# A change to a kernel

A Trainium2 kernel in raw Bass. Each change is traced through the code before it is run; then its result is given, and at the end why.

## The inputs

From the reference program:

~~~python
kernel_name = 'mk_adj_resnorm_d1_adj_1024_13214b'
_drawn_inputs = setup_inputs
def setup_inputs(seed: int = 0):
    np.random.seed(seed)
    _w = jnp.asarray
    def _rec_inputs():
        import jax
        import jax.numpy as jnp
        _gk = jax.random.key(seed)
        x = -0.000125 + 0.9999 * jax.random.normal(jax.random.fold_in(_gk, 1), (16, 1024, 1024), jnp.float32)
        _a = jax.random.bernoulli(jax.random.fold_in(_gk, 2), 0.03125, (16, 1024, 1024))
        _a = jnp.logical_or(_a, jnp.swapaxes(_a, -1, -2))
        _a = jnp.logical_or(_a, jnp.eye(1024, dtype=bool))
        _af = _a.astype(jnp.float32)
        _af = _af * jax.random.uniform(jax.random.fold_in(_gk, 3), (16, 1024, 1024), jnp.float32, 0.05, 0.999994)
        adj = _af
        return x, adj
    x, adj = _rec_inputs()
    def _L0_gnn_setup():
        import jax, jax.numpy as jnp
        import numpy as np
        B, N, H, E = (64, 512, 1024, 4)
        BN_EPS = 1e-05
        key = jax.random.key(seed)
        ks = jax.random.split(key, 6)
        x = jax.random.normal(ks[0], (B, N, H), dtype=jnp.float32)
        adj = jax.random.uniform(ks[1], (B, N, N), dtype=jnp.float32)
        stdv = 1.0 / np.sqrt(H)
        expert_w = jax.random.uniform(ks[2], (E, H, H), minval=-stdv, maxval=stdv, dtype=jnp.float32)
        r_std = 1.0 / np.sqrt(H)
        router_w = jax.random.uniform(ks[3], (H, E), minval=-r_std, maxval=r_std, dtype=jnp.float32)
        router_b = jax.random.uniform(ks[4], (E,), minval=-r_std, maxval=r_std, dtype=jnp.float32)
        bn_gamma = jnp.ones((E, H), dtype=jnp.float32)
        bn_beta = jnp.zeros((E, H), dtype=jnp.float32)
        return {'x': x, 'adj': adj, 'router_w': router_w, 'router_b': router_b, 'expert_w': expert_w, 'bn_gamma': bn_gamma, 'bn_beta': bn_beta}
    _L0_gnn_all = _L0_gnn_setup()
    _L0_gnn_in = {k: v for k, v in _L0_gnn_all.items() if k in ('router_w', 'router_b', 'expert_w', 'bn_gamma', 'bn_beta', )}
    del _L0_gnn_all
    return {
        "x": x,
        "adj": adj,
        "L0_gnn_router_w": _L0_gnn_in["router_w"],
        "L0_gnn_router_b": _L0_gnn_in["router_b"],
        "L0_gnn_expert_w": _L0_gnn_in["expert_w"],
        "L0_gnn_bn_gamma": _L0_gnn_in["bn_gamma"],
        "L0_gnn_bn_beta": _L0_gnn_in["bn_beta"],
    }
def setup_inputs(seed=0):
    import zlib
    import numpy as np
    out = dict(_drawn_inputs(seed))
    spreads = {'L0_gnn_bn_gamma': (1.0, 0.2), 'L0_gnn_bn_beta': (0.0, 0.1)}
    factors = {}
    for name, (base, spread) in spreads.items():
        noise = np.random.default_rng([zlib.crc32(name.encode()), seed]).standard_normal(out[name].shape)
        drawn = base * np.exp(spread * noise) if base else spread * noise
        out[name] = jnp.asarray(drawn.astype(out[name].dtype))
    for name, factor in factors.items():
        out[name] = (out[name] * factor).astype(out[name].dtype)
    return out
~~~

## The kernel

This version passes the check below. Parts that the changes do not touch are left out, as marked.

~~~python
import math
from contextlib import ExitStack
import concourse.bass as bass
from concourse import mybir
F32 = mybir.dt.float32
F32R = mybir.dt.float32r
BF16 = mybir.dt.bfloat16
U32 = mybir.dt.uint32
ALU = mybir.AluOpType
ACT = mybir.ActivationFunctionType
AX_X = mybir.AxisListType.X
P = 128
BANK = 512
BN_EPS = 1e-5
LN_EPS = 1e-5
STEPS = 7
RUNS = 2
ALL = RUNS * STEPS
def graph_layer(nc, x, adj, router_w, router_b, expert_w, bn_gamma, bn_beta, y):
    B, N, H = x.shape
    E = router_w.shape[1]
    K = expert_w.shape[2]
    C = H // P
    HALF = N // 2
    HC = C // 2
    assert N == H == K and C == 8 and E == 4 and HALF == BANK
    SCORES = 8
    GB = 2 * E * C
    QUADRANT = 32
    QUADS = P // QUADRANT
    RAWS = 2
    adj_blocks = adj.rearrange("b (c i r) (j m) -> b c j r i m", i=QUADS, r=QUADRANT, j=QUADS)
    x_rows = x.rearrange("b (c p) (i h) -> b c p i h", p=P, i=2)
    x_blocks = x.rearrange("b (p j c) (i h) -> b i j p c h", p=P, j=2, i=2)
    w_blocks = expert_w.rearrange("e (j t p) (i k) -> e i j p t k", j=2, p=P, i=2)
    outT_blocks = nc.dram_tensor("outT_scratch", (B, 2, 2, P, HC * HALF), F32, kind="Internal").ap()
    TILES = HALF // P
    x_pairs = x.rearrange("b (j p t) h -> (b j) p (t h)", t=2, p=P)
    y_pairs = y.rearrange("b (j p t) h -> (b j) p (t h)", t=2, p=P)
    with ExitStack() as whole:
        def sem(name):
            return whole.enter_context(nc.semaphore(name))
        def sb(name, shape, dt=F32):
            return whole.enter_context(nc.sbuf_tensor(name, shape, dt))
        KB = 1024
        at = -(-nc.sbuf_base // 32) * 32
        sb("region", [P, (200 * KB + at - nc.sbuf_base) // 4])
        ADJ, LSRC, ZT, SR, TR, OUT, RAW = (at + n * 32 * KB for n in range(7))
        def place(name, shape, offset, dt=F32):
            return nc.alloc_sbuf_tensor_at(name, shape, dt, offset=offset)
        adjT = place("adjT", [P, C, N], ADJ)
        L = [place(f"l{n}", [P, HC, HALF], LSRC + n * 8 * KB) for n in range(4)]
        zT = place("zT", [P, 4, HC, HALF], ZT)
        out = place("out", [P, 4, HC, HALF], OUT)
        s_hi = [place(f"s_hi{q}", [P, 2, HALF], SR + q * 8 * KB, F32R) for q in range(4)]
        s_lo = [place(f"s_lo{q}", [P, 2, HALF], SR + q * 8 * KB + 4 * KB, F32R) for q in range(4)]
        s_sum = [place(f"s_sum{q}", [P, 2, HALF], SR + q * 8 * KB + 4 * KB) for q in range(4)]
        t_hi = [place(f"t_hi{q}", [P, 2, HALF], TR + q * 8 * KB, F32R) for q in range(4)]
        t_lo = [place(f"t_lo{q}", [P, 2, HALF], TR + q * 8 * KB + 4 * KB, F32R) for q in range(4)]
        t_sum = [place(f"t_sum{q}", [P, 2, HALF], TR + q * 8 * KB + 4 * KB) for q in range(4)]
        adj_raw = [place(f"adj_raw{i}", [P, QUADS, N // QUADS], RAW + i * 4 * KB) for i in range(RAWS)]
        adj_first = [place(f"adj_first{c}", [P, N], ZT + c * 4 * KB) for c in range(C)]
        def quarter(tile, i, j, u=None):
            first, last = (0, HC) if u is None else (2 * u, 2 * u + 2)
            if tile is adjT:
                return tile[:, i * HC + first:i * HC + last, j * HALF:(j + 1) * HALF]
            return tile[:, 2 * i + j, first:last, :]
        def whole_block(tile, i, j):
            return quarter(tile, i, j).rearrange("p c n -> p (c n)")
        def part(tile, u):
            return tile[:, 2 * u:2 * u + 2, :]
        SLOTS = 6
        out_pieces = [(quarter(zT, 0, 1), quarter(zT, 0, 0)), (quarter(zT, 1, 0), quarter(zT, 1, 1))]
        out_pieces += [[place(f"out_piece{o}_{i}", [P, HC, HALF], o + i * 8 * KB)[:] for i in range(2)]
                       for o in (SR, TR)]
        out_pieces += [(quarter(out, 0, j), quarter(out, 1, j)) for j in range(2)]
        X_AT = ((LSRC, LSRC + 16 * KB), (LSRC + 24 * KB, LSRC + 8 * KB), (SR + 16 * KB, SR + 24 * KB),
                (TR + 16 * KB, TR + 24 * KB), (ADJ, ADJ + 8 * KB), (ADJ + 16 * KB, ADJ + 24 * KB))
        x_pieces = [[place(f"x_piece{s}_{h}", [P, 2, H], o) for h, o in enumerate(pair)] for s, pair in enumerate(X_AT)]
        bn_scratch = place("bn_scratch", [P, BANK], RAW)
        last_junk = [place(f"last_junk{c}", [P, HALF], RAW + 2 * KB + c * KB, BF16) for c in range(HC)]
        ones = sb("ones", [P, P])
        ident = sb("ident", [P, P])
        sums = sb("sums", [P, B, C, 3])
        junk = sb("junk", [P, 2, HALF], BF16)
        scale, shift = sb("scale", [P, B, C]), sb("shift", [P, B, C])
        choice = sb("choice", [1, B])
        choice_all = sb("choice_all", [P, B])
        gb_rows = place("gb_rows", [GB, P], RAW)
        minus_half = sb("minus_half", [P, E, C])
        r_w = sb("r_w", [P, SCORES, H // QUADRANT])
        r_b = sb("r_b", [1, SCORES])
        quadrant_sums = sb("quadrant_sums", [P, H // QUADRANT])
        shares = sb("shares", [P, SCORES])
        scores, score_sums = sb("scores", [1, SCORES]), sb("score_sums", [1, SCORES])
        best = sb("best", [1, 8])
        best_at = sb("best_at", [1, 8], U32)
        is_expert = sb("is_expert", [P, E, B])
        per_count = sb("per_count", [P, E])
        small_at = [RAW + 6 * KB]
        def small(name, shape):
            size = 4 * math.prod(shape[1:])
            small_at[0] += -(-size // 32) * 32
            return place(name, shape, small_at[0] - -(-size // 32) * 32)
        by_expert_of = small("by_expert_of", [P, 4, E, C])
        totals, gamma_beta = by_expert_of[:, 0:2], by_expert_of[:, 2:4]
# ... lines 107 to 116 left out
        ln_minus_mean, ln_var_eps, ln_scale, ln_shift = ([ln_mean_etc[:, k, s, :] for s in range(SLOTS)] for k in range(4))
        assert small_at[0] <= RAW + 8 * KB
        acc = [whole.enter_context(nc.psum_tensor(f"acc{i}", [P, HC, BANK], F32)) for i in range(2)]
        tile_ps = [acc[t // 2][:, 2 * (t % 2):2 * (t % 2) + 2, :].rearrange("p a b -> p (a b)") for t in range(4)]
        p_gb = acc[0][:, 0, 0:GB]
        p_choice = acc[0][:, HC - 1, 0:B]
        def sums_of(b, c, k):
            if isinstance(b, int) and b == B - 1:
                return last_sums[:, 0, c, k:k + 1]
            return sums[:, bass.ds(b, 1), c, k:k + 1].rearrange("p a b -> p (a b)")
        L11, L12, L21, L22 = L
        xs = quarter(out, 0, 1)
        first_lanes = [xs[:, 0:2, :], xs[:, 2:4, :], quarter(out, 0, 0, 0), quarter(out, 0, 0, 1)]
        r_w_rows = quarter(out, 1, 0)[:, 0, 0:QUADRANT * E]
        const_ready = sem("const_ready")
        carried = sem("carried")
# ... lines 133 to 145 left out
        scores_read, chosen, choice_noted, choice_spread = (sem(n) for n in (
            "scores_read", "chosen", "choice_noted", "choice_spread"))
        out_stored = [sem(f"out_stored{n}") for n in range(4)]
        squared = sem("squared")
        bn_steps, bn_var, bn_inverse, bn_ready = (sem(n) for n in ("bn_steps", "bn_var", "bn_inverse", "bn_ready"))
        out_in = [sem(f"out_in{s}") for s in range(SLOTS)]
        x_in, y_stored = ([[sem(f"{n}{s}_{h}") for h in range(2)] for s in range(SLOTS)] for n in ("x_in", "y_stored"))
        last_banks, last_copied = sem("last_banks"), sem("last_copied")
# ... lines 154 to 156 left out
        def pairs_after(b, j, u):
            return b * (2 * ALL) + (2 * j + u + 1)
        def splits_after(b, j, u, stationary_only=False):
            return b * (4 * ALL) + (4 * j + 2 * u + (1 if stationary_only else 2))
        def combined_after(b, j, n):
            return b * 32 + (j // STEPS * 16 + n)
        ACT_FIRST, DVE_FIRST = 5, 3
        def act_evac_after(b, run, n):
            return b * 10 + (ACT_FIRST + 5 * run + n)
        def dve_evac_after(b, run, n):
            return b * 6 + (DVE_FIRST + 3 * run + n)
        def l_landed(b, run):
            return b * 32 + (16 if run == 0 else 32)
        LAST_SQUARES = 3 * HC
        LOW, HIGH = slice(0, HC), slice(HC, C)
        CYCLES = 2 * (B - 1) // SLOTS
        def load_x_block(queue, n, b):
            queue.dma_start(L[n][:], x_blocks[b, n // 2, n % 2]).then_inc(l_in[n], 16)
        def load_first_adj(queue, c):
            queue.dma_start(adj_first[c][:], adj[0, c * P:(c + 1) * P, :]).then_inc(adj_first_in[c], 16)
        def flip_tile(c):
            return tile_ps[c if c < HC else 2 + c % 2]
        def flipped(c):
            return flip_tile(c).rearrange("p (c n) -> p c n", c=C)
        def store_rows(queue, pair, s, h):
            queue.dma_start(y_pairs[pair], x_pieces[s][h][:].rearrange("p t h -> p (t h)")).then_inc(y_stored[s][h], 16)
        with nc.Block() as block:
            @block.sync
            def _(sp):
                def load_adj(tile, src, landed):
                    for j in range(QUADS):
                        sp.dma_start(tile[j * QUADRANT:(j + 1) * QUADRANT], src[j]).then_inc(landed, 16)
                def load_x(n, b):
                    load_x_block(sp, n, b)
# ... lines 191 to 201 left out
                def load_next_adj(b, c):
                    sp.wait_ge(adj_turned, b * C + (C + c - 1))
                    load_adj(adj_raw[c % RAWS], adj_blocks[b + 1, c], adj_in[c % RAWS])
                def load_experts(b):
                    sp.wait_ge(chosen, b + 1)
                    sp.sem_inc(carried, 1)
                    e = sp.value_load(best_at[0:1, 0:1], min_val=0, max_val=E - 1)
                    for n, step in ((0, 3), (2, 4), (3, 5), (1, 6)):
                        sp.wait_ge(lo_ready, splits_after(b, step, 1))
                        sp.dma_start(L[n][:], w_blocks[e, n // 2, n % 2]).then_inc(l_in[n], 16)
                def load_next_x(b, n, step):
                    sp.wait_ge(lo_ready, splits_after(b, STEPS + step, 1))
                    load_x(n, b + 1)
                with sp.Fori(0, B - 1) as b:
                    for c in range(RAWS):
                        load_next_adj(b, c)
                    load_experts(b)
                    load_next_x(b, 0, 3)
                    load_next_adj(b, 2)
                    load_next_x(b, 2, 4)
                    load_next_adj(b, 3)
                    load_next_adj(b, 4)
                    load_next_x(b, 3, 5)
                    load_next_adj(b, 5)
                    load_next_adj(b, 6)
                    load_next_x(b, 1, 6)
                    load_next_adj(b, 7)
                last = B - 1
                load_experts(last)
                for n, table in enumerate((bn_gamma, bn_beta)):
                    sp.dma_start(gb_rows[n * E * C:(n + 1) * E * C, :],
                                 table.rearrange("e (c p) -> (e c) p", p=P)).then_inc(gb_in, 16)
                def load_out(graph, j, s, i):
                    sp.dma_start(out_pieces[s][i].rearrange("p c n -> p (c n)"), outT_blocks[graph, i, j]).then_inc(out_in[s], 16)
                def load_rows(pair, s, h):
                    sp.dma_start(x_pieces[s][h][:].rearrange("p t h -> p (t h)"), x_pairs[pair]).then_inc(x_in[s][h], 16)
                sp.wait_ge(lo_ready, splits_after(last, 6, 1))
                for j in range(2):
                    for h in range(2):
                        load_rows(4 * last + 2 * j + h, 4 + j, h)
                for n in range(4):
                    sp.wait_ge(out_stored[n], 16 * B)
                for s, h, step in ((0, 0, 3), (0, 1, 4), (1, 0, 5), (1, 1, 6)):
                    sp.wait_ge(lo_ready, splits_after(last, STEPS + step, 1))
                    load_out(0, s, s, h)
                    load_rows(2 * s + h, s, h)
                sp.wait_ge(pairs_done, pairs_after(last, ALL - 2, 1))
                for s in (2, 3):
                    for i in range(2):
                        load_out(1, s % 2, s, i)
                sp.wait_ge(pairs_done, pairs_after(last, ALL - 1, 1))
                for s in (2, 3):
                    for h in range(2):
                        load_rows(2 * s + h, s, h)
                for s in (4, 5):
                    sp.wait_ge(tile_turned, (s - 3) * TILES)
                    for i in range(2):
                        load_out(2, s % 2, s, i)
                    for h in range(2):
                        sp.wait_ge(y_stored[s][h], 16)
                        load_rows(2 * s + h, s, h)
                with sp.Fori(0, CYCLES - 1) as i:
                    for s in range(SLOTS):
                        sp.wait_ge(tile_turned, i * (SLOTS * TILES) + (2 + s + 1) * TILES)
                        for n in range(2):
                            load_out(i * 3 + (3 + s // 2), s % 2, s, n)
                        for h in range(2):
                            sp.wait_ge(y_stored[s][h], i * 16 + (32 if s > 3 else 16))
                            load_rows(i * (2 * SLOTS) + (2 * SLOTS + 2 * s + h), s, h)
                i = CYCLES - 1
                for s in range(SLOTS):
                    for h in range(2):
                        sp.wait_ge(y_ready, (i * SLOTS + 2 + s) * 2 + (h + 1))
                        store_rows(sp, i * 2 * SLOTS + 2 * s + h, s, h)
            @block.gpsimd
            def _(pool):
                pool.memset(ones[:], 1.0).then_inc(const_ready, 1)
                pool.memset(ident[:], 0.0).then_inc(const_ready, 1)
                pool.wait_ge(const_ready, 2)
                pool.affine_select(out=ident[:], in_=ident[:], compare_op=ALU.not_equal, fill=1.0, base=0,
                                   pattern=[[-1, P]], channel_multiplier=1).then_inc(const_ready, 1)
                pool.memset(minus_half[:], -0.5).then_inc(const_ready, 1)
                def sum_rows(b, c, into, landed):
                    if landed is not None:
                        pool.wait_ge(x_summed, landed)
                        pool.sem_inc(carried, 1)
                        pool.dma_start(into, x_rows[b, c], accum_op=ALU.add).then_inc(x_summed, 16)
                    else:
                        pool.dma_start(into, x_rows[b, c]).then_inc(x_summed, 16)
                pool.wait_ge(l_in[3], 16)
                for c in range(C):
                    sum_rows(0, c, first_lanes[c % 4], 64 if c >= 4 else None)
                def score(b):
                    pool.wait_ge(shares_ready, b + 1)
                    pool.sem_inc(carried, 1)
                    pool.tensor_reduce(score_sums[:], shares[:], mybir.AxisListType.C, ALU.add).then_inc(scored, 1)
                score(0)
                with pool.Fori(0, B - 1) as b:
                    pool.wait_ge(out_stored[1], b * 16 + 16)
                    pool.wait_ge(squared, b * C + 1)
                    pool.sem_inc(carried, 1)
                    for c in range(C):
                        sum_rows(b + 1, c, xs[:, 0:2, :], b * 128 + (128 + 16 * c) if c else None)
                    score(b + 1)
                pool.wait_ge(const_ready, 4)
                pool.wait_ge(bn_var, 1)
                pool.tensor_tensor(var, var, minus_half[:], ALU.pow).then_inc(bn_inverse, 1)
                for n, half in ((2, HIGH), (3, LOW)):
                    pool.wait_ge(bn_var, n)
                    pool.tensor_tensor(of_last[:, 1, half], of_last[:, 1, half], minus_half[:, 0, half],
                                       ALU.pow).then_inc(bn_inverse, 1)
                def scale_and_shift(n, s, h):
                    two = slice(2 * h, 2 * h + 2)
                    pool.wait_ge(ln_var, n * 2 + (h + 1))
                    pool.tensor_tensor(ln_scale[s][:, two], ln_var_eps[s][:, two], minus_half[:, 0, 0:2],
                                       ALU.pow).then_inc(ln_scaled, 1)
                    pool.wait_ge(ln_scaled, n * 2 + (h + 1))
                    pool.tensor_tensor(ln_shift[s][:, two], ln_minus_mean[s][:, two], ln_scale[s][:, two],
                                       ALU.mult).then_inc(ln_ready, 1)
# ... lines 321 to 328 left out
            def _(pe):
                def pair(bank_set, step, u, banks=None):
                    q = (2 * step + u) % 4
                    first, close = step % STEPS in (0, 1, 3) and u == 0, u == 1
                    for t in range(2):
                        for i in range(HC):
                            rows = slice(i * P, (i + 1) * P)
                            for n, (st, mv) in enumerate(((s_hi, t_hi), (s_hi, t_lo), (s_lo, t_hi))):
                                last = pe.matmul(acc[bank_set][:, i, :], st[q][:, t, rows], mv[q][:, t, :],
                                                 start=(first and t == 0 and n == 0),
                                                 stop=(close and t == 1 and n == 2), skip_group_check=True)
                            if banks is not None and t == 1 and i < HC - 1:
                                last.then_inc(banks, 1)
                    last.then_inc(pairs_done, 1)
                def run_of(b, run, before_pair=None):
                    for s in range(STEPS):
# ... lines 345 to 353 left out
                        for u in range(2):
                            if before_pair is not None:
                                before_pair(s, u)
                            pe.wait_ge(lo_ready, splits_after(b, run * STEPS + s, u))
                            ends = isinstance(b, int) and (b, run, s, u) == (B - 1, 1, STEPS - 1, 1)
                            pair(bank_set, run * STEPS + s, u, last_banks if ends else None)
                def spread_choice(s, u):
                    if (s, u) == (2, 1):
                        pe.wait_ge(choice_noted, B + 1)
                        pe.wait_ge(gb_in, 32)
                        pe.wait_ge(dve_evac, dve_evac_after(B - 1, 1, 1))
                        pe.matmul(p_choice, ones[0:1, :], choice[:], start=True, stop=True)
                        pe.transpose(p_gb, gb_rows[:], ident[0:GB, 0:GB]).then_inc(choice_spread, 1)
                    if (s, u) == (3, 0):
                        pe.wait_ge(bn_steps, 2)
                def flip(c):
                    rows = adj_first[c][:].rearrange("n (p c) -> n c p", c=C)
                    pe.wait_ge(adj_first_in[c], 16)
                    if HC <= c < HC + 2:
                        pe.wait_ge(adj_turned, c - 1)
                    if c >= HC + 2:
                        pe.wait_ge(late_turned, c - HC - 1)
                    for m in range(C):
                        last = pe.transpose(flip_tile(c)[:, m * P:(m + 1) * P], rows[:, m, :], ident[:])
                    last.then_inc(adj_flipped, 1)
                def flip_late(s, u):
                    if (s, u) == (0, 1):
                        flip(C - 2)
                        flip(C - 1)
                    if (s, u) == (1, 0):
                        pe.wait_ge(late_turned, HC)
# ... lines 385 to 394 left out
                def turn_unit(n, s):
                    first = n if isinstance(n, int) else 2
                    for t in range(TILES):
                        pe.wait_ge(tile_added, n * TILES + (t + 1))
                        for c in range(C):
                            if first == 0 and t % 2 == 0 and c == 0:
                                pe.wait_ge(relu_done, t // 2 + 2)
                            if first == 1 and t == 0 and c == 0:
                                pe.wait_ge(relu_done, 5)
                            if first > 1 and t == 0 and c % HC == 0:
                                pe.wait_ge(relu_done, n * 2 + (c // HC + 2))
                            by_tile = out_pieces[s][c // HC].rearrange("p c (h n t) -> p c h t n", h=2, t=2)
                            last = pe.transpose(tile_ps[t][:, c * P:(c + 1) * P], by_tile[:, c % HC, t // 2, t % 2, :],
                                                ident[:])
# ... lines 409 to 415 left out
            def _(act):
# ... lines 417 to 422 left out
                act.sem_inc(squared, 1)
                for s in out_stored:
                    act.sem_inc(s, 16)
                def prepare(b, j, u):
                    b, j = b + j // ALL, j % ALL
                    run, s = divmod(j, STEPS)
                    q = (2 * j + u) % 4
                    r = zT if run else adjT
                    if s == 0 and isinstance(b, int) and b == 0 and j == 0 and u == 0:
                        act.wait_ge(x_first_in, 16)
                    elif s == 0:
                        act.wait_ge(l_in[0], l_landed(b, run))
                    elif s == 1:
                        act.wait_ge(l_in[1], l_landed(b, run))
                    elif s == 2:
                        act.wait_ge(combined, combined_after(b, j, 4 + 5 * u + 2))
                    elif s in (3, 4):
                        act.wait_ge(combined, combined_after(b, j, 2 * u + s - 2))
                    elif s == 5:
                        act.wait_ge(combined, combined_after(b, j, 2 * u + 2))
                    else:
                        act.wait_ge(combined, combined_after(b, j, 4 + 5 * u + 4))
                    if s != 2 and not (isinstance(b, int) and b == 0 and j < 2):
                        act.wait_ge(pairs_done, pairs_after(b, j - 2, u))
                    source = (part(L11, u), part(L12, u), s_sum[q][:], part(L11, u), part(L21, u), part(L22, u),
                              part(L12, u))[s]
                    act.activation(s_hi[q][:], source, ACT.Copy).then_inc(hi_ready, 1)
                    if s == 0:
                        if run:
                            act.wait_ge(dve_evac, dve_evac_after(b, 0, 1))
                        else:
                            act.wait_ge(adj_turned, b * C + HC)
                    elif s == 1:
                        if run:
                            act.wait_ge(dve_evac, dve_evac_after(b, 0, 3))
                    elif s == 2:
                        act.wait_ge(combined, combined_after(b, j, 4 + 5 * u + 3))
                    elif s == 3:
                        act.wait_ge(combined, combined_after(b, j, 14 + u + 1))
                    elif s == 4:
                        act.wait_ge(combined, combined_after(b, j, 4 + 5 * u + 1))
                    elif s == 5:
                        act.wait_ge(combined, combined_after(b, j, 4 + 5 * u + 5))
                    source = (quarter(r, 0, 0, u), quarter(r, 1, 0, u), t_sum[q][:], quarter(r, 0, 1, u),
                              quarter(r, 0, 0, u), quarter(r, 1, 0, u), quarter(r, 1, 1, u))[s]
                    act.activation(t_hi[q][:], source, ACT.Copy).then_inc(hi_ready, 1)
                def evacuate(b, j):
                    run, s = divmod(j, STEPS)
                    if s not in (0, 2, 3, 4, 6):
                        return
                    dest = out if run else zT
                    i2, j2 = {0: (0, 0), 2: (1, 0), 3: (1, 1), 4: (0, 1), 6: (0, 1)}[s]
                    if run and s != 6:
                        act.wait_ge(out_stored[2 * i2 + j2], b * 16 + 16)
                        if s == 4:
                            act.wait_ge(shares_ready, min(b + 2, B) if isinstance(b, int) else b + 2)
                    if s == 6:
                        act.wait_ge(dve_evac, dve_evac_after(b, run, 2))
                    by_bank = isinstance(b, int) and (b, j) == (B - 1, ALL - 1)
                    if not by_bank:
                        act.wait_ge(pairs_done, pairs_after(b, j, 1))
                    if run and s == 6:
                        act.sem_inc(carried, 1)
                        for c in range(HC):
                            if by_bank and c < HC - 1:
                                act.wait_ge(last_banks, c + 1)
                            elif by_bank:
                                act.wait_ge(pairs_done, pairs_after(b, j, 1))
                            last = act.activation(quarter(out, 0, 1)[:, c, :], acc[(run + s) % 2][:, c, :], ACT.Copy,
                                                  accum_out=sums_of(b, c, 1))
                            if isinstance(b, int) and c < HC - 1:
                                last.then_inc(last_copied, 1)
                        last.then_inc(act_evac, 1)
                        return
                    act.activation(quarter(dest, i2, j2), acc[(run + s) % 2][:], ACT.Copy).then_inc(act_evac, 1)
                def square(b, n):
                    act.wait_ge(squared, b * C + (n + 1))
                    act.sem_inc(carried, 1)
                    c = (n + HC) % C
                    i, row = divmod(c, HC)
                    act.activation(junk[:], out[:, 2 * i:2 * i + 2, row, :], ACT.Square,
                                   accum_out=sums_of(b, c, 2)).then_inc(squared, 1)
                def square_last(n, i, j):
                    for c in range(HC):
                        act.wait_ge(squared, (B - 1) * C + (n * HC + c + 1))
                        act.activation(junk[:, 0, :], quarter(out, i, j)[:, c, :], ACT.Square,
                                       accum_out=last_sums[:, 1, i * HC + c, j:j + 1]).then_inc(squared, 1)
                def store(b, half):
                    for j2 in range(2):
                        n = 2 * half + j2
                        act.dma_start(outT_blocks[b, half, j2], whole_block(out, half, j2)).then_inc(out_stored[n], 16)
                def step(b, j):
                    evacuate(b, j)
                    prepare(b, j + 2, 1)
                    if j == ALL - 1:
                        act.wait_ge(dve_evac, dve_evac_after(b, 1, 3))
                        square(b, 0)
                    elif j < 3 and not isinstance(b, int):
                        square(b - 1, 2 * j + 2)
                    prepare(b, j + 3, 0)
                    if j == STEPS + 5:
                        act.wait_ge(dve_evac, dve_evac_after(b, 1, 3))
                        store(b, 1)
                    if j == ALL - 1:
                        square(b, 1)
                        act.wait_ge(act_evac, act_evac_after(b, 1, 5))
                        store(b, 0)
                    elif j < 3 and not isinstance(b, int):
                        square(b - 1, 2 * j + 3)
                def take_flipped(c):
                    act.wait_ge(adj_flipped, c + 1)
                    act.activation(adjT[:, :, c * P:(c + 1) * P], flipped(c), ACT.Copy).then_inc(late_turned, 1)
                for j, c in ((0, HC), (1, HC + 2)):
                    prepare(0, j, 0)
                    prepare(0, j, 1)
                    take_flipped(c)
                    take_flipped(c + 1)
                prepare(0, 2, 0)
                for j in range(STEPS):
                    step(0, j)
                with act.Fori(0, B - 1) as b:
                    for j in range(STEPS, ALL):
                        step(b, j)
                    for j in range(STEPS):
                        step(b + 1, j)
                last = B - 1
                for j in range(STEPS, ALL):
                    evacuate(last, j)
                    if j + 2 < ALL:
                        prepare(last, j + 2, 1)
                    if j + 3 < ALL:
                        prepare(last, j + 3, 0)
                    for n, (done_at, i, j2) in enumerate(((STEPS + 2, 0, 0), (STEPS + 4, 1, 1), (STEPS + 5, 1, 0))):
                        if j == done_at:
                            act.wait_ge(dve_evac, dve_evac_after(last, 1, n + 1))
                            square_last(n, i, j2)
                def relu(piece, cols, scales, shifts):
                    for c in range(HC):
                        last = act.activation(piece[:, c, cols], piece[:, c, cols], ACT.Relu,
                                              bias=shifts[:, c:c + 1], scale=scales[:, c:c + 1])
                    return last
                def relu_last(s, i, cols=slice(0, HALF)):
                    chunks = slice(i * HC, (i + 1) * HC)
                    return relu(out_pieces[s][i], cols, last_scale[:, chunks], last_shift[:, chunks])
                def relu_piece(i, s, n):
                    if n == 0:
                        act.wait_ge(out_in[s], i * 32 + 32)
                        act.sem_inc(carried, 1)
                    graph, chunks = i * 3 + s // 2, slice(n * HC, (n + 1) * HC)
                    relu(out_pieces[s][n], slice(0, HALF), scale[:, graph, chunks],
                         shift[:, graph, chunks]).then_inc(relu_done, 1)
                def normalise(n, s, h):
                    act.wait_ge(ln_ready, n * 2 + (h + 1))
                    for t in range(2):
                        row = x_pieces[s][h][:, t, :]
                        last = act.activation(row, row, ACT.Identity, bias=ln_shift[s][:, 2 * h + t:2 * h + t + 1],
                                              scale=ln_scale[s][:, 2 * h + t:2 * h + t + 1])
                    last.then_inc(y_ready, 1)
                def normalise_and_store(n, s, h, pair):
                    normalise(n, s, h)
                    act.wait_ge(y_ready, n * 2 + (h + 1))
                    store_rows(act, pair, s, h)
                act.wait_ge(bn_ready, 1)
                relu_last(4, 1).then_inc(relu_done, 1)
                act.wait_ge(bn_ready, 2)
                for h in range(2):
                    relu_last(4, 0, slice(2 * h * P, 2 * (h + 1) * P)).then_inc(relu_done, 1)
                for n in (1, 0):
                    relu_last(5, n).then_inc(relu_done, 1)
                normalise_and_store(0, 4, 0, 4 * last)
                act.wait_ge(bn_ready, 3)
                relu_piece(0, 0, 0)
                normalise_and_store(0, 4, 1, 4 * last + 1)
                relu_piece(0, 0, 1)
# ... lines 597 to 609 left out
                for s in range(SLOTS):
                    for h in range(2):
                        act.wait_ge(y_stored[s][h], 16 * (CYCLES + (1 if s > 3 else 0)))
            @block.vector
            def _(dve):
                dve.sem_inc(dve_evac, DVE_FIRST)
                dve.memset(choice[:], 0.0).then_inc(choice_noted, 1)
                def turn(c, raw, landed):
                    dve.wait_ge(*landed)
                    dve.transpose(adjT[:, :, c * P:(c + 1) * P].rearrange("p c (i r) -> p c i r", r=QUADRANT),
                                  raw[:].rearrange("p i (r c) -> p c i r", r=QUADRANT)).then_inc(adj_turned, 1)
                def turn_next(b, c):
                    turn(c, adj_raw[c % RAWS], (adj_in[c % RAWS], b * 256 + 64 * (c // RAWS + 1)))
                def sum_blocks(b, j, u):
                    b, j = b + j // ALL, j % ALL
                    run, s = divmod(j, STEPS)
                    q = (2 * j + u) % 4
                    r = zT if run else adjT
                    r11, r12, r21, r22 = (quarter(r, i, jj, u) for i in range(2) for jj in range(2))
                    l11, l12, l21, l22 = (part(t, u) for t in L)
                    def combine(dest, a, c, op):
                        dve.tensor_tensor(dest, a, c, op).then_inc(combined, 1)
# ... lines 632 to 655 left out
                def take_lo(b, j, u):
                    b, j = b + j // ALL, j % ALL
                    run, s = divmod(j, STEPS)
                    q = (2 * j + u) % 4
                    r = zT if run else adjT
                    r11, r12, r21, r22 = (quarter(r, i, jj, u) for i in range(2) for jj in range(2))
                    l11, l12, l21, l22 = (part(t, u) for t in L)
                    dve.wait_ge(hi_ready, splits_after(b, j, u, True))
# ... lines 664 to 668 left out
                def prepare(b, j, u):
                    sum_blocks(b, j, u)
                    take_lo(b, j, u)
                def add_and_sum(b, first, half, other):
                    for c in range(HC):
                        dest = quarter(out, first // HC, half)[:, c, :]
                        last = dve.scalar_tensor_tensor(out=dest, in0=dest, scalar=1.0, in1=other(c), op0=ALU.mult,
                                                        op1=ALU.add, accum_out=sums_of(b, first + c, half))
                    last.then_inc(dve_evac, 1)
                def add_product(b, j):
                    run, s = divmod(j, STEPS)
                    dest = quarter(out if run else zT, 0 if s == 1 else 1, 0)
                    dve.wait_ge(act_evac, act_evac_after(b, run, 1 if s == 1 else 2))
                    dve.wait_ge(pairs_done, pairs_after(b, j, 1))
                    if run:
                        add_and_sum(b, 0 if s == 1 else HC, 0, lambda c: acc[(run + s) % 2][:, c, :])
                    else:
                        dve.tensor_tensor(dest, dest, acc[(run + s) % 2][:], ALU.add).then_inc(dve_evac, 1)
                def add_c22(b, run):
                    tile = out if run else zT
                    dve.wait_ge(act_evac, act_evac_after(b, run, 4))
                    if run:
                        add_and_sum(b, HC, 1, lambda c: quarter(out, 0, 1)[:, c, :])
                    else:
                        dve.tensor_tensor(quarter(tile, 1, 1), quarter(tile, 1, 1), quarter(tile, 0, 1),
                                          ALU.add).then_inc(dve_evac, 1)
                def share_out(b):
# ... lines 696 to 698 left out
                    if isinstance(b, int):
                        dve.tensor_tensor(xs, xs, quarter(out, 0, 0), ALU.add).then_inc(x_sums_joined, 1)
                        dve.wait_ge(x_sums_joined, 2)
                        dve.tensor_tensor(two, two, free, ALU.add).then_inc(x_sums_joined, 1)
# ... lines 703 to 728 left out
                TURNS_BEFORE = (0, 1, 3, 5, 7)
                def step(b, j):
                    if j % STEPS in (1, 5):
                        add_product(b, j)
                    prepare(b, j + 2, 1)
                    if STEPS < j < STEPS + 6:
                        turn_next(b, TURNS_BEFORE[j - STEPS - 1])
                    if j % STEPS == 4:
                        add_c22(b, j // STEPS)
                    prepare(b, j + 3, 0)
                    if STEPS + 1 < j < STEPS + 5:
                        turn_next(b, TURNS_BEFORE[j - STEPS - 1] + 1)
                    if j == STEPS + 2:
                        share_out(b + 1)
                    if j == STEPS + 4:
                        choose(b + 1)
# ... lines 745 to 755 left out
                def place_router():
                    dve.wait_ge(router_in, (QUADS + 1) * 16)
                    dve.transpose(r_w[:, 0:E, :], r_w_rows.rearrange("p (r e) -> p e r", e=E)).then_inc(router_dve, 1)
                    dve.wait_ge(router_dve, 1)
                    for e in range(E, SCORES):
                        dve.tensor_copy(r_w[:, e, :], r_w[:, E - 1, :])
                        last = dve.tensor_copy(r_b[:, e:e + 1], r_b[:, E - 1:E])
                    last.then_inc(x_sums_joined, 1)
# ... lines 764 to 776 left out
                def then(instruction):
                    done[0] += 1
                    instruction.then_inc(bn_steps, 1)
                    dve.wait_ge(bn_steps, done[0])
                def experts_of_graphs():
                    dve.wait_ge(choice_spread, 1)
                    then(dve.tensor_copy(choice_all[:], p_choice))
                    then(dve.tensor_copy(gamma_beta.rearrange("p g e c -> p (g e c)"), p_gb))
                    for e in range(E):
                        last = dve.tensor_scalar(is_expert[:, e, :], choice_all[:], float(e), None, ALU.is_equal)
                    then(last)
                    then(dve.tensor_reduce(per_count[:], is_expert[:], AX_X, ALU.add))
                    then(dve.tensor_scalar(per_count[:], per_count[:], float(N), 1.0, ALU.mult, ALU.max))
                    then(dve.reciprocal(per_count[:], per_count[:]))
                is_last = is_expert[:, :, B - 1]
                count_of = per_count[:].unsqueeze(1).unsqueeze(3).to_broadcast([P, 2, E, C])
                def totals_before():
                    G = B - 1
# ... lines 795 to 815 left out
                    variance(mean, var, minus_sq[:].rearrange("p (e c) -> p e c", e=E))
                def variance(first, second, scratch):
                    then(dve.scalar_tensor_tensor(out=scratch, in0=first, scalar=-1.0, in1=first, op0=ALU.mult,
                                                  op1=ALU.mult))
                    dve.scalar_tensor_tensor(out=second, in0=scratch, scalar=BN_EPS, in1=second, op0=ALU.add,
                                             op1=ALU.add).then_inc(bn_var, 1)
                def factors_before():
# ... lines 823 to 830 left out
                    for table, own in ((var, scale), (mean, shift)):
# ... lines 832 to 834 left out
                        then(dve.tensor_reduce(own[:], products, AX_X, ALU.add))
                def add_last(half, j):
                    then(dve.scalar_tensor_tensor(out=of_last[:, 0:2, half], in0=last_sums[:, :, half, j],
                                                  scalar=last_count[:], in1=of_last[:, 0:2, half], op0=ALU.mult,
                                                  op1=ALU.add))
                def factors_of_last(n, half):
                    variance(of_last[:, 0, half], of_last[:, 1, half], minus_sq[:, 0:HC])
                    dve.wait_ge(bn_inverse, n)
                    then(dve.tensor_tensor(last_scale[:, half], of_last[:, 1, half], of_last[:, 2, half], ALU.mult))
                    then(dve.tensor_tensor(last_shift[:, half], of_last[:, 0, half], last_scale[:, half], ALU.mult))
                    then(dve.tensor_tensor(last_shift[:, half], of_last[:, 3, half], last_shift[:, half], ALU.subtract))
                    dve.sem_inc(bn_ready, 1)
                def factors_after():
                    products = bn_scratch[:, 0:B * C].rearrange("p (b c) -> p b c", b=B)
                    for own, table in ((last_scale, scale), (last_shift, shift)):
                        then(dve.tensor_tensor(products, of_last_expert[:].unsqueeze(2).to_broadcast([P, B, C]),
                                               own[:].unsqueeze(1).to_broadcast([P, B, C]), ALU.mult))
                        then(dve.tensor_tensor(table[:], table[:], products, ALU.add))
                    dve.sem_inc(bn_ready, 1)
                def square_last():
                    for c in range(HC):
                        if c < HC - 1:
                            dve.wait_ge(last_copied, c + 1)
                        else:
                            dve.wait_ge(act_evac, act_evac_after(B - 1, 1, 5))
                        half_row = quarter(out, 0, 1)[:, c, :]
                        last = dve.scalar_tensor_tensor(out=last_junk[c][:], in0=half_row, scalar=1.0, in1=half_row,
                                                        op0=ALU.mult, op1=ALU.mult, accum_out=last_sums[:, 1, c, 1:2])
                    then(last)
# ... lines 864 to 888 left out
                def add_and_measure(n, s, h, landed):
                    dve.wait_ge(x_in[s][h], landed)
                    for t in (2 * h, 2 * h + 1):
                        row = x_pieces[s][h][:, t % 2, :]
                        dve.wait_ge(tile_turned, n * TILES + (t + 1))
                        dve.tensor_tensor(row, row, tile_ps[t], ALU.add).then_inc(tile_added, 1)
                        dve.wait_ge(tile_added, n * TILES + (TILES + t + 1))
                        for half in range(2):
# ... lines 897 to 914 left out
INPUTS = ["x", "adj", "L0_gnn_router_w", "L0_gnn_router_b", "L0_gnn_expert_w", "L0_gnn_bn_gamma", "L0_gnn_bn_beta"]
def kernel(**inputs):
# ... lines 917 to 921 left out
    for name in INPUTS:
        a = np.ascontiguousarray(inputs[name])
        arrays[f"in_{name}"] = a
        args.append(nc.dram_tensor(f"in_{name}", a.shape, mybir.dt.from_np(a.dtype), kind="ExternalInput").ap())
    y = nc.dram_tensor("out_y", inputs["x"].shape, F32, kind="ExternalOutput").ap()
# ... lines 927 to 929 left out
~~~

## The check

Each version is built for the chip and then run in the instruction-level simulator with its race detector on. The run must end, and the outputs must be finite and agree with the reference within bounds. A version can fail by a data race, a semaphore race, a deadlock, NaN or inf, wrong values, a read of memory that it has not written, or a refusal by the build. The simulator fills memory that was never written with NaN and refuses most reads of bytes that still belong to an earlier tile.

## Change 1, to the kernel above

~~~diff
--- before.py
+++ after.py
@@ -33,7 +33,7 @@
     x_rows = x.rearrange("b (c p) (i h) -> b c p i h", p=P, i=2)
     x_blocks = x.rearrange("b (p j c) (i h) -> b i j p c h", p=P, j=2, i=2)
     w_blocks = expert_w.rearrange("e (j t p) (i k) -> e i j p t k", j=2, p=P, i=2)
-    outT_blocks = nc.dram_tensor("outT_scratch", (B, 2, 2, P, HC * HALF), F32, kind="Internal").ap()
+    outT_units = nc.dram_tensor("outT_scratch", (B, 2, P, C * HALF), F32, kind="Internal").ap()
     TILES = HALF // P
     x_pairs = x.rearrange("b (j p t) h -> (b j) p (t h)", t=2, p=P)
     y_pairs = y.rearrange("b (j p t) h -> (b j) p (t h)", t=2, p=P)
@@ -64,18 +64,23 @@
             first, last = (0, HC) if u is None else (2 * u, 2 * u + 2)
             if tile is adjT:
                 return tile[:, i * HC + first:i * HC + last, j * HALF:(j + 1) * HALF]
-            return tile[:, 2 * i + j, first:last, :]
+            return tile[:, 2 * j + i if tile is out else 2 * i + j, first:last, :]
+        def half_unit(b, i, j):
+            return outT_units[b, j, :, i * (HC * HALF):(i + 1) * (HC * HALF)]
         def whole_block(tile, i, j):
             return quarter(tile, i, j).rearrange("p c n -> p (c n)")
         def part(tile, u):
             return tile[:, 2 * u:2 * u + 2, :]
         SLOTS = 6
-        out_pieces = [(quarter(zT, 0, 1), quarter(zT, 0, 0)), (quarter(zT, 1, 0), quarter(zT, 1, 1))]
+        out_pieces = [(quarter(zT, i, 0), quarter(zT, i, 1)) for i in range(2)]
         out_pieces += [[place(f"out_piece{o}_{i}", [P, HC, HALF], o + i * 8 * KB)[:] for i in range(2)]
                        for o in (SR, TR)]
         out_pieces += [(quarter(out, 0, j), quarter(out, 1, j)) for j in range(2)]
         X_AT = ((LSRC, LSRC + 16 * KB), (LSRC + 24 * KB, LSRC + 8 * KB), (SR + 16 * KB, SR + 24 * KB),
                 (TR + 16 * KB, TR + 24 * KB), (ADJ, ADJ + 8 * KB), (ADJ + 16 * KB, ADJ + 24 * KB))
+        out_units = [zT[:, 2 * j:2 * j + 2].rearrange("p i c n -> p (i c n)") for j in range(2)]
+        out_units += [place(f"out_unit{o}", [P, C * HALF], o)[:] for o in (SR, TR)]
+        out_units += [out[:, 2 * j:2 * j + 2].rearrange("p i c n -> p (i c n)") for j in range(2)]
         x_pieces = [[place(f"x_piece{s}_{h}", [P, 2, H], o) for h, o in enumerate(pair)] for s, pair in enumerate(X_AT)]
         bn_scratch = place("bn_scratch", [P, BANK], RAW)
         last_junk = [place(f"last_junk{c}", [P, HALF], RAW + 2 * KB + c * KB, BF16) for c in range(HC)]
@@ -232,7 +237,9 @@
                     sp.dma_start(gb_rows[n * E * C:(n + 1) * E * C, :],
                                  table.rearrange("e (c p) -> (e c) p", p=P)).then_inc(gb_in, 16)
                 def load_out(graph, j, s, i):
-                    sp.dma_start(out_pieces[s][i].rearrange("p c n -> p (c n)"), outT_blocks[graph, i, j]).then_inc(out_in[s], 16)
+                    sp.dma_start(out_pieces[s][i].rearrange("p c n -> p (c n)"), half_unit(graph, i, j)).then_inc(out_in[s], 16)
+                def load_unit(graph, j, s):
+                    sp.dma_start(out_units[s], outT_units[graph, j]).then_inc(out_in[s], 16)
                 def load_rows(pair, s, h):
                     sp.dma_start(x_pieces[s][h][:].rearrange("p t h -> p (t h)"), x_pairs[pair]).then_inc(x_in[s][h], 16)
                 sp.wait_ge(lo_ready, splits_after(last, 6, 1))
@@ -243,28 +250,25 @@
                     sp.wait_ge(out_stored[n], 16 * B)
                 for s, h, step in ((0, 0, 3), (0, 1, 4), (1, 0, 5), (1, 1, 6)):
                     sp.wait_ge(lo_ready, splits_after(last, STEPS + step, 1))
-                    load_out(0, s, s, h)
+                    load_out(0, s, s, 1 - h if s == 0 else h)
                     load_rows(2 * s + h, s, h)
                 sp.wait_ge(pairs_done, pairs_after(last, ALL - 2, 1))
                 for s in (2, 3):
-                    for i in range(2):
-                        load_out(1, s % 2, s, i)
+                    load_unit(1, s % 2, s)
                 sp.wait_ge(pairs_done, pairs_after(last, ALL - 1, 1))
                 for s in (2, 3):
                     for h in range(2):
                         load_rows(2 * s + h, s, h)
                 for s in (4, 5):
                     sp.wait_ge(tile_turned, (s - 3) * TILES)
-                    for i in range(2):
-                        load_out(2, s % 2, s, i)
+                    load_unit(2, s % 2, s)
                     for h in range(2):
                         sp.wait_ge(y_stored[s][h], 16)
                         load_rows(2 * s + h, s, h)
                 with sp.Fori(0, CYCLES - 1) as i:
                     for s in range(SLOTS):
                         sp.wait_ge(tile_turned, i * (SLOTS * TILES) + (2 + s + 1) * TILES)
-                        for n in range(2):
-                            load_out(i * 3 + (3 + s // 2), s % 2, s, n)
+                        load_unit(i * 3 + (3 + s // 2), s % 2, s)
                         for h in range(2):
                             sp.wait_ge(y_stored[s][h], i * 16 + (32 if s > 3 else 16))
                             load_rows(i * (2 * SLOTS) + (2 * SLOTS + 2 * s + h), s, h)
@@ -500,7 +504,7 @@
                     act.sem_inc(carried, 1)
                     c = (n + HC) % C
                     i, row = divmod(c, HC)
-                    act.activation(junk[:], out[:, 2 * i:2 * i + 2, row, :], ACT.Square,
+                    act.activation(junk[:], out[:].rearrange("p (j i) c n -> p i j c n", i=2)[:, i, :, row, :], ACT.Square,
                                    accum_out=sums_of(b, c, 2)).then_inc(squared, 1)
                 def square_last(n, i, j):
                     for c in range(HC):
@@ -510,7 +514,7 @@
                 def store(b, half):
                     for j2 in range(2):
                         n = 2 * half + j2
-                        act.dma_start(outT_blocks[b, half, j2], whole_block(out, half, j2)).then_inc(out_stored[n], 16)
+                        act.dma_start(half_unit(b, half, j2), whole_block(out, half, j2)).then_inc(out_stored[n], 16)
                 def step(b, j):
                     evacuate(b, j)
                     prepare(b, j + 2, 1)
@@ -566,7 +570,7 @@
                     return relu(out_pieces[s][i], cols, last_scale[:, chunks], last_shift[:, chunks])
                 def relu_piece(i, s, n):
                     if n == 0:
-                        act.wait_ge(out_in[s], i * 32 + 32)
+                        act.wait_ge(out_in[s], i * 16 + (32 if s < 2 else 16))
                         act.sem_inc(carried, 1)
                     graph, chunks = i * 3 + s // 2, slice(n * HC, (n + 1) * HC)
                     relu(out_pieces[s][n], slice(0, HALF), scale[:, graph, chunks],
~~~

### Trace

1. The diff, hunk by hunk.
- DRAM scratch `outT_blocks` (B,2,2,P,2048) becomes `outT_units` (B,2,P,4096), indexed graph, j, partition, and i along the row.
- `quarter` maps `out` at 2j+i; `zT` stays at 2i+j. `half_unit` is new.
- `out_pieces[0]` is reordered, and `out_units` adds six [P,4096] views.
- `load_out` goes through `half_unit`; `load_unit` is added with one increment of 16.
- The first loads of slot 0 use `1 - h`; slots 2 to 5 and the loop use `load_unit`.
- `square` reads `out` through a rearranged pattern.
- `store` writes `half_unit`.
- The `out_in` threshold in `relu_piece` becomes `i * 16 + (32 if s < 2 else 16)`.

2. DRAM size and agreement. Old: 4·128·2048 elements per graph. New: 2·128·4096, the same. The store of (half, j2) writes `outT_units[b, j2, :, half*2048:(half+1)*2048]`. `load_out(graph, j, s, i)` reads `outT_units[graph, j, :, i*2048...]`. `load_unit` reads `outT_units[graph, j]`, so its row is i=0 followed by i=1. The four stores per stored graph cover (j, i) in {0,1}² without overlap, so every byte of it has one writer.

3. Is any direct index into `out` left on the old layout? New slots: (0,0)→0, (1,0)→1, (0,1)→2, (1,1)→3. `xs`, `first_lanes`, `r_w_rows`, `evacuate`, `add_and_sum`, `add_c22` and both `square_last` functions use `quarter`. `square` is the one printed direct user besides the new `out_units`. Its rearrangement splits dim 1 as (j i) with i=2, so `[:, i, :, row, :]` picks slots i and 2+i, which are quarters (i,0) and (i,1). For n=0: c=4, i=1, row=0, slots 1 and 3, row 0. For n=4: c=0, slots 0 and 2. For n=7: c=3, row 3 of slots 0 and 2. The shape is [P,2,512], matching `junk[:]`; dim 0 remains the partition and the later steps stay within the row. Legal and correct. Part of `share_out` is left out; its printed lines use `xs` and `quarter(out, 0, 0)`, which follow the move.

4. Do the moved quarters break a guard? Guards are named by quarter. `evacuate` waits `out_stored[2*i2+j2]`, and `store` increments `out_stored[2*half+j2]` for `whole_block(out, half, j2)`. Pair (0,1) uses semaphore 1 both times and now slot 2 both times. The pool loop waits `out_stored[1]` and `squared` before writing `xs`, also slot 2. In the prologue, `first_lanes` occupies slots 2 and 0, and `r_w_rows` slot 1: still disjoint. No other printed placement is based on OUT.

5. Do the views agree? `out_units[4]` is `out[:, 0:2]`, slots 0 and 1; `out_pieces[4]` is (0,0),(1,0), the same slots in i order. `out_units[5]` is slots 2 and 3, equal to (0,1),(1,1). `out_units[0]` is zT slots 0,1 and `out_pieces[0]` is quarter(zT,0,0),(0,1), slots 0,1. Slot 1 is zT 2,3. For SR and TR, 4096·4 = 16 KiB from the base, and the pieces lie at 0 and 8 KiB. The (p, i c n) grouping is contiguous, so flattening is legal.

6. First loads of slot 0, where zT is freed gradually. Old h=0, after step 3, loaded piece 0, which was zT slot 1. New h=0 has i=1, and `out_pieces[0][1]` is zT slot 1: the same bytes, with source half i=1. h=1, after step 4, has i=0 and writes zT slot 0. Does step 3 release slot 1? Stage 3 of `prepare` reads `quarter(r, 0, 1, u)` and stage 4 reads `quarter(r, 0, 0, u)`; the waits are `lo_ready` for those splits, u=1. The low part waits on `hi_ready`, so ScalarE's read is over too. Stages 5 and 6 read (1,0) and (1,1), the targets for slot 1 in that order. Had i stayed h, zT slot 0 would be overwritten too early; `1 - h` prevents it. The bodies of `sum_blocks` and `take_lo` are partly left out, but the released addresses at each wait are unchanged.

7. Slots 2 and 3 load 16 KiB at SR and TR after `pairs_after(last, ALL - 2, 1)`. That pair, step 12, used q=0,1, exactly the first 16 KiB. Step 13 uses q=2,3, bytes 16 to 32 KiB. The unit ends at 16 KiB, so it does not reach them. Their `x_pieces` wait for step 13.

8. `out_in` counts. B=16, CYCLES = 30/6 = 5. Slots 0 and 1: two halves, 32; then one unit per loop trip, giving 48, 64, 80, 96. The waits for i=0..4 are 32, 48, 64, 80, 96. Slots 2 to 5: 16, 32, 48, 64, 80; the waits are i*16+16, the same. Could a later DMA on the semaphore fill an earlier count? The next load of slot s waits for `tile_turned` of the prior unit, which needs `relu_done`, which follows the prior `out_in` wait. So only one unit is in flight per semaphore, and slots 0 and 1 wait for the full total of their two halves. The Trainium skill's warning on shared DMA semaphores is therefore met: the full count is awaited before anything consumes data.

9. WAR in the loop. At i=0, s=0 the wait is 3*TILES, so units 0 (slot 4), 1 (slot 5), and 2 (slot 0) are turned; the unit overwrites both pieces. A middle trip i=2, s=3 waits (12+6)*TILES, through unit 17, which is slot 3 of cycle 2. The last trip i=3, s=5 waits (18+8)*TILES, through unit 25, slot 5 of cycle 3. It loads graph 9+3+2=14, the last stored graph. Slot 4 first loads after `TILES`, when unit 0 is turned; slot 5 after 2·TILES. Piece-level waits in `turn_unit` count `relu_done`, two per unit from unit 2 on, and the number of `relu_piece` increments did not change.

10. DRAM ordering. `sp.wait_ge(out_stored[n], 16 * B)` for all four n: the initial 16 plus 15 stores gives 256, before any load. Both halves of every unit have landed.

11. DMA legality. `half_unit` is [128, 2048] with row pitch 4096, last dim contiguous. A unit is 128 runs of 16 KiB, under the 64 KiB row length mentioned by the Trainium skill's page "DMA: Bandwidth & Descriptors", and outermost 128. No dtype cast occurs. The loop variable stays a leading index, with constants in the others.

12. Lines 597 to 609 are left out; the printed `relu_piece` holds the sole printed wait on `out_in`, and its new formula matches. The riskiest access is the first load into zT through `1 - h`, closed by `sp.wait_ge(lo_ready, splits_after(last, STEPS + step, 1))` with the same bytes per step. Nothing found fails; the forecast is a pass.

Verdict before the run: it passes the check (chance of passing: 93 in 100).

### Result

The version read memory that it had not written, or went out of bounds.

~~~text
RuntimeError: Attempt to read data for sbuf tensor out_piece114816_0_90 (id: 48) accessed memory that's potentially conflicting with
  - out_unit114816_94 (line 50, 
~~~

## Trying a fix

The message, cut after "(line 50,", refuses a read through `out_piece114816_0_90` because its bytes still belong to `out_unit114816_94`; id 48 is the piece's. 114816 is their common offset, `SR`. The change's `out_units += [place(f"out_unit{o}", ...)]` puts new tensors over the pieces at `SR` and `TR`. `load_unit` now writes slots 2 and 3 through those tensors, while `relu` and the transposes in `turn_unit` still read through the separately placed pieces, which nothing writes any more. Step 5 compared addresses only; the simulator also tracks which placed tensor owns the bytes. Slots 0, 1, 4 and 5 are safe, since both views come from `zT` or `out`. The load and its readers need one tensor: place each unit once and slice its pieces from it. Splitting the load again would undo the change. `TR` has the same slip.

~~~diff
--- before.py
+++ after.py
@@ -74,11 +74,11 @@
         SLOTS = 6
         out_pieces = [(quarter(zT, i, 0), quarter(zT, i, 1)) for i in range(2)]
-        out_pieces += [[place(f"out_piece{o}_{i}", [P, HC, HALF], o + i * 8 * KB)[:] for i in range(2)]
-                       for o in (SR, TR)]
+        unit_tiles = [place(f"out_unit{o}", [P, 2, HC, HALF], o) for o in (SR, TR)]
+        out_pieces += [[tile[:, i, :, :] for i in range(2)] for tile in unit_tiles]
         out_pieces += [(quarter(out, 0, j), quarter(out, 1, j)) for j in range(2)]
         X_AT = ((LSRC, LSRC + 16 * KB), (LSRC + 24 * KB, LSRC + 8 * KB), (SR + 16 * KB, SR + 24 * KB),
                 (TR + 16 * KB, TR + 24 * KB), (ADJ, ADJ + 8 * KB), (ADJ + 16 * KB, ADJ + 24 * KB))
         out_units = [zT[:, 2 * j:2 * j + 2].rearrange("p i c n -> p (i c n)") for j in range(2)]
-        out_units += [place(f"out_unit{o}", [P, C * HALF], o)[:] for o in (SR, TR)]
+        out_units += [tile[:].rearrange("p i c n -> p (i c n)") for tile in unit_tiles]
         out_units += [out[:, 2 * j:2 * j + 2].rearrange("p i c n -> p (i c n)") for j in range(2)]
         x_pieces = [[place(f"x_piece{s}_{h}", [P, 2, H], o) for h, o in enumerate(pair)] for s, pair in enumerate(X_AT)]
~~~

At `SR` and `TR` one tensor per slot now serves the load, the ReLU and the transposes, so no read meets a foreign owner. The unit remains 2·4·512 floats, 16 KiB, and piece 1 still starts at 8 KiB, so addresses, semaphore counts and space do not change. Piece views keep the shape [P, HC, HALF]. The remaining risk is a fault later in the loop that the early stop hid; steps 8 and 9 cover its counts and overwrites. Chance of passing: 91 in 100.

The patched version passed the check.

The pass confirms that one placed tensor per slot ends the refusal, and the check found no second fault behind it; the patched version was not run on a chip. By the code the program moves the same bytes under the same waits, so the patch only quiets the check, by meeting its ownership rule, and gives up no part of the change. "which nothing writes any more" is too wide: `relu_piece` writes its results through these pieces; no load does.

## Why change 1 failed

The deciding rule comes from the check: most reads are refused while their bytes belong to a tensor other than the one they name. The passing kernel also laid its pieces over `s_hi` and other tensors, but its `load_out` wrote through `out_pieces[s][i]`, the name that was read later, so each load handed the bytes to its reader. By the code, a chip would read the same landed bytes after the full count, so only the checker objects; that is not run.

The trace in hindsight. Step 5 went wrong. It says of SR and TR that "4096·4 = 16 KiB from the base, and the pieces lie at 0 and 8 KiB", and rests the agreement of pieces and unit on equal addresses. It assumed that equal bytes under two `place` calls are the same tile.

The `out_in` count in step 8 is right: it orders the load before the read. It does not make the reader's tensor the owner of the bytes, and no step asked about that.

The printed lines sufficed: for slots 2 and 3 the load's destination and the reader's source come from separate `place` calls, and the check's text states the refusal.

Step 12 named the `1 - h` load as the riskiest access; its two sides are views of one `zT`, so this rule did not threaten it. The semaphore totals of step 8 and the loop thresholds of step 9 hold, and the patched version passed with them unchanged.

To carry over. When a change moves a write, by a DMA or by an engine, to a newly placed alias, check for each read of those bytes that it and the last write before it use views of one tensor.
